# Gated masked cross-attention followed by a top-2 mixture-of-experts feed-forward

A Trainium2 kernel in raw Bass, and a series of changes to it. Each change is traced through the code, then its result is given.

The kernel first runs masked cross-attention over eight groups of 512 tokens with two buffer slots, picks two experts per token, and scatters the normalised rows into `sorted_rows` by indirect DMA. It then walks 71 tiles of 128 rows: the tensor engine computes gate, up and down products, and GpSimd adds the weighted rows into `out`. Weights and activations are split into float32r high and low parts, the high part by the scalar engine and the low part by the vector engine, and the weights of experts 1 to 7 are cut piece by piece during the first tiles unless `skewed` is set, in which case all are cut before them. The tile loop is pipelined: in turn j the tensor engine works on tile j and on the first layer of tile j + 1. Order comes from hand-placed semaphores and from each engine's queue; the Trainium skill's PSUM page states that the scalar and vector queues are strict FIFO and that matmuls complete in program order.

## The inputs

The reference program's inputs, by name, type and shape:

~~~text
x: float32 [4, 1024, 256]
ctx_1024: float32 [4, 77, 256]
_lenS2: int32 [4]
g_xattn: float32 [1]
g_ffn: float32 [1]
L0_xattn_W: float32 [256, 256]
L0_xattn_b: float32 [256]
L0_ffn_router_w: float32 [8, 256]
L0_ffn_w_gate: float32 [8, 512, 256]
L0_ffn_w_up: float32 [8, 512, 256]
L0_ffn_w_down: float32 [8, 256, 512]
~~~

## The kernel

This version passes the check below.

~~~python
import concourse.bass as bass
from concourse import mybir
from contextlib import ExitStack
F32 = mybir.dt.float32
F32R = mybir.dt.float32r
BF16 = mybir.dt.bfloat16
I32 = mybir.dt.int32
U32 = mybir.dt.uint32
ALU = mybir.AluOpType
ACT = mybir.ActivationFunctionType
AX = mybir.AxisListType
P = 128
BATCH, SEQ, D = 4, 1024, 256
CTX = 77
NE, HID, TOPK = 8, 512, 2
N = BATCH * SEQ
DC, HC = D // P, HID // P
G = 4
GROUPS = N // (G * P)
HALF = GROUPS // 2
NT = N // P
QT = SEQ // P
KR = 96
OW = D + NE
EPS = 1e-5
MASKED = -float(2 ** 100)
REGION = N + P
TILES = (TOPK * N - NE) // P + NE
SPARE = TILES - TOPK * N // P
ROW = D + 1 + NE
TOK, CW = D, D + 1
XR = 4
TURNS = (TILES - 2) // XR
DOWN = 2 * HID
HALVES, HW = DC, DOWN + HC // DC * D
PIECE = HALVES * HW // XR
EARLY = 6
def moe_flamingo(nc, x, xT, ctx_rows, ctxT, lens, g_x, g_f, w_rows, wT, b_row, b_col, router, weights, out):
    sorted_rows = nc.dram_tensor("sorted_rows", (NE * REGION + SPARE * P, ROW), F32, kind="Internal").ap()
    es = ExitStack()
    with es:
        def sb(name, shape, dt=F32, stack=es):
            return stack.enter_context(nc.sbuf_tensor(name, shape, dt))
        def pb(name, shape, stack):
            return stack.enter_context(nc.psum_tensor(name, shape, F32))
        def sem(name):
            return es.enter_context(nc.semaphore(name))
        ident = sb("ident", [P, P])
        gates = sb("gates", [P, 2])
        tile_expert = sb("tile_expert", [1, TILES], I32)
        tile_row = sb("tile_row", [1, TILES], I32)
        pad_row = sb("pad_row", [1, NE], I32)
        skewed = sb("skewed", [1, 1], I32)
        pad_tile = sb("pad_tile", [P, ROW])
        lo = ExitStack()
        raw = [sb(f"raw{h}", [P, NE, HW], F32, lo) for h in range(HALVES)]
        lo.close()
        w_low = [sb(f"w_low{h}", [P, NE * HW], F32R) for h in range(HALVES)]
        w_high0 = sb("w_high0", [P, NE * HW], F32R)
        a = ExitStack()
        xg = sb("xg", [P, 2, G, D], F32, a)
        x2 = sb("x2", [P, 2, G, D], F32, a)
        xTg = sb("xTg", [P, 2, DC, G * P], F32, a)
        pay = sb("pay", [P, 2, G, ROW], F32, a)
        kr = sb("kr", [KR, BATCH, D], F32, a)
        krT = sb("krT", [P, BATCH, DC, KR], F32, a)
        ctxT_sb = sb("ctxT_sb", [P, DC, BATCH * CTX], F32, a)
        w_sb = sb("w_sb", [P, DC, D], F32, a)
        wT_sb = sb("wT_sb", [P, DC, OW], F32, a)
        brow = sb("brow", [1, OW], F32, a)
        bcol = sb("bcol", [P, DC], F32, a)
        ones_row = sb("ones_row", [1, CTX], F32, a)
        vw = sb("vw", [CTX, BATCH, OW], F32, a)
        kst = sb("kst", [KR, BATCH, 6], F32, a)
        kmv = sb("kmv", [KR, BATCH, 2], F32, a)
        lens_i = sb("lens_i", [P, BATCH], I32, a)
        lens_f = sb("lens_f", [P, BATCH], F32, a)
        graw = sb("graw", [P, 2], F32, a)
        kpos = sb("kpos", [P, CTX], F32, a)
        qpos = sb("qpos", [P, QT], F32, a)
        kmask = sb("kmask", [P, BATCH * CTX], F32, a)
        qmask = sb("qmask", [P, NT], F32, a)
        tri = sb("tri", [P, P], BF16, a)
        ones = sb("ones", [P, P], BF16, a)
        iota_e = sb("iota_e", [P, NE], F32, a)
        region = sb("region", [P, NE], F32, a)
        tok = sb("tok", [P, NT], I32, a)
        st1 = sb("st1", [P, G, 6], F32, a)
        mv1 = sb("mv1", [P, G, 2], F32, a)
        sm = sb("sm", [P, 2, G, CTX], F32, a)
        mx = sb("mx", [P, G], F32, a)
        ve = sb("ve", [P, 2, 2 * G], F32, a)
        lnv = sb("lnv", [P, 2 * G], F32, a)
        rt0 = sb("rt0", [P, 2 * G], F32, a)
        rt0sq = sb("rt0sq", [P, 2 * G], F32, a)
        rt0v = sb("rt0v", [P, 2 * G], F32, a)
        rt0c = sb("rt0c", [P, 2 * G], F32, a)
        rt = sb("rt", [P, 2, 2 * G], F32, a)
        nb = sb("nb", [P, 2, G], F32, a)
        sr = sb("sr", [P, 2, G, NE], F32, a)
        ex = sb("ex", [P, 2, G, CTX], F32, a)
        rs = sb("rs", [P, 2, G], F32, a)
        eT = sb("eT", [CTX, G * P], F32, a)
        rg = sb("rg", [P, G], F32, a)
        rgt = sb("rgt", [P, G], F32, a)
        lg0 = sb("lg0", [P, G, NE], F32, a)
        lg1 = sb("lg1", [P, G, NE], F32, a)
        lg = sb("lg", [P, G, NE], F32, a)
        st2 = sb("st2", [P, G, 6], F32, a)
        mv2 = sb("mv2", [P, G, 2], F32, a)
        rstd2 = sb("rstd2", [P, 2, G], F32, a)
        nmr2 = sb("nmr2", [P, 2, G], F32, a)
        m8 = sb("m8", [P, G, NE], F32, a)
        mi = sb("mi", [P, G, NE], U32, a)
        oh = sb("oh", [P, TOPK, G, NE], F32, a)
        picks = sb("picks", [P, G, NE], BF16, a)
        npicks = sb("npicks", [P, NE], F32, a)
        carry = sb("carry", [P, NE], BF16, a)
        dl = sb("dl", [P, G], F32, a)
        ed = sb("ed", [P, G], F32, a)
        ed1 = sb("ed1", [P, G], F32, a)
        rw = sb("rw", [P, G], F32, a)
        wk = sb("wk", [P, TOPK, G], F32, a)
        cw = sb("cw", [P, TOPK, G, NE], F32, a)
        place = sb("place", [P, G, NE], F32, a)
        po = sb("po", [P, TOPK, G, NE], F32, a)
        slot = sb("slot", [P, 2, TOPK, G], I32, a)
        need = sb("need", [1, NE], F32, a)
        start = sb("start", [1, NE], F32, a)
        skew_f = sb("skew_f", [1, 1], F32, a)
        soon = sb("soon", [1, NE], F32, a)
        J = sb("J", [1, TILES], F32, a)
        cnt = sb("cnt", [1, NE], F32, a)
        nti = sb("nti", [1, NE], I32, a)
        nts = sb("nts", [1, NE], I32, a)
        ntf = sb("ntf", [1, NE], F32, a)
        cum = sb("cum", [1, NE], F32, a)
        one8 = sb("one8", [1, NE], F32, a)
        past = sb("past", [1, TILES, NE], F32, a)
        pastn = sb("pastn", [1, TILES, NE], F32, a)
        tex = sb("tex", [1, TILES], F32, a)
        before = sb("before", [1, TILES], F32, a)
        rel = sb("rel", [1, TILES], F32, a)
        rel128 = sb("rel128", [1, TILES], F32, a)
        S = pb("S", [P, 2, 512], a)
        ET = pb("ET", [P, 512], a)
        R = pb("R", [P, 512], a)
        O = pb("O", [P, G, 512], a)
        a.close()
        w_high = [w_high0, sb("w_high1", [P, NE * HW], F32R)]
        xt = sb("xt", [P, XR, ROW])
        xtT = sb("xtT", [P, 2, 2, D], F32R)
        hid = sb("hid", [P, 2, HID])
        hT = sb("hT", [P, 2, HID], F32R)
        y = sb("y", [P, 2, D])
        XT = pb("XT", [P, 2, 512], es)
        GT = pb("GT", [P, 512], es)
        UP = pb("UP", [P, 512], es)
        HT = pb("HT", [P, 512], es)
        Y = pb("Y", [P, 2, 512], es)
        kr_zeroed = sem("kr_zeroed")
        small_loaded = sem("small_loaded")
        pool_consts = sem("pool_consts")
        pads_ready = sem("pads_ready")
        setup_steps = sem("setup_steps")
        keys_centred = sem("keys_centred")
        krT_ready = sem("krT_ready")
        krT_copied = sem("krT_copied")
        wr_ready = sem("wr_ready")
        wr_copied = sem("wr_copied")
        vw_ready = sem("vw_ready")
        vw_copied = sem("vw_copied")
        gates_ready = sem("gates_ready")
        raw_loaded = sem("raw_loaded")
        raw_late = sem("raw_late")
        dve_steps = sem("dve_steps")
        var_ready = sem("var_ready")
        ln_ready = sem("ln_ready")
        rsqrt_ready = sem("rsqrt_ready")
        scores_ready = sem("scores_ready")
        scores_free = sem("scores_free")
        negmax_ready = sem("negmax_ready")
        exp_ready = sem("exp_ready")
        expT_ready = sem("expT_ready")
        expT_copied = sem("expT_copied")
        attn_ready = sem("attn_ready")
        attn_used = sem("attn_used")
        bias2_ready = sem("bias2_ready")
        rows_normed = sem("rows_normed")
        gap_ready = sem("gap_ready")
        gap_exp_ready = sem("gap_exp_ready")
        picks_ready = sem("picks_ready")
        ranks_ready = sem("ranks_ready")
        slots_ready = sem("slots_ready")
        counts_ready = sem("counts_ready")
        table_steps = sem("table_steps")
        tables_ready = sem("tables_ready")
        pads_written = sem("pads_written")
        tileT_ready = sem("tileT_ready")
        tile_high = sem("tile_high")
        tile_low = sem("tile_low")
        gate_ready = sem("gate_ready")
        silu_ready = sem("silu_ready")
        up_ready = sem("up_ready")
        hidden_ready = sem("hidden_ready")
        hiddenT_ready = sem("hiddenT_ready")
        hidden_high = sem("hidden_high")
        hidden_low = sem("hidden_low")
        down_ready = sem("down_ready")
        y_ready = sem("y_ready")
        y_added = sem("y_added")
        weight_high = sem("weight_high")
        weight_low = sem("weight_low")
        passed_sp = sem("passed_sp")
        passed_pool = sem("passed_pool")
        passed_dve = sem("passed_dve")
        x_loaded = [sem(f"x_loaded{i}") for i in range(2)]
        xT_loaded = [sem(f"xT_loaded{i}") for i in range(2)]
        x2_stored = [sem(f"x2_stored{i}") for i in range(2)]
        scattered = [sem(f"scattered{i}") for i in range(2)]
        tile_loaded = [sem(f"tile_loaded{i}") for i in range(XR)]
        SCATTERED0 = 16 * TOPK * G
        X2_STORED0 = 16
        Y_READY0 = 2
        Y_ADDED0 = 16 * 2
        SMALL = 16 * (BATCH + 9)
        STEPS = 26
        def turns(eng, turn):
            with eng.Fori(0, HALF - 1) as i:
                turn(2 * i, 0, i, 2)
                turn(2 * i + 1, 1, i, 2)
            turn(GROUPS - 2, 0, HALF - 1, 1)
            turn(GROUPS - 1, 1, HALF - 1, 0)
        block = es.enter_context(nc.Block())
        @block.sync
        def _(sp):
            x_v = x.rearrange("(n p) d -> p n d", p=P)
            out_v = out[0:N, :].rearrange("(n p) d -> p n d", p=P)
            xT_v = xT.rearrange("(c p) n -> p c n", p=P)
            def load_x(g, r):
                sp.dma_start(xg[:, r], x_v[:, bass.ds(g * G, G), :]).then_inc(x_loaded[r], 16)
            def load_xT(g, r):
                sp.dma_start(xTg[:, r], xT_v[:, :, bass.ds(g * (G * P), G * P)]).then_inc(xT_loaded[r], 16)
            def load_weights(e, done):
                for h in range(HALVES):
                    sp.dma_start(raw[h][:, bass.ds(e, 1), :].rearrange("p e n -> p (e n)"),
                                 weights[bass.ds(e, 1), :, h].rearrange("e p n -> p (e n)")).then_inc(done, 16)
            def small(dst, src):
                sp.dma_start(dst, src).then_inc(small_loaded, 16)
            sp.sem_inc(x2_stored[0], X2_STORED0)
            sp.sem_inc(x2_stored[1], X2_STORED0)
            sp.wait_ge(kr_zeroed, 1)
            small(kr[0:CTX, :, :], ctx_rows.rearrange("b k d -> k b d"))
            for b in range(BATCH):
                small(kr[CTX:CTX + NE, b, :], router)
            small(graw[:, 0:1], g_x.to_broadcast([P, 1]))
            small(graw[:, 1:2], g_f.to_broadcast([P, 1]))
            small(lens_i[:], lens.to_broadcast([P, BATCH]))
            small(w_sb[:], w_rows.rearrange("(c p) d -> p c d", p=P))
            small(bcol[:], b_col)
            small(ctxT_sb[:], ctxT.rearrange("(c p) k -> p c k", p=P))
            small(wT_sb[:, :, 0:D], wT.rearrange("(c p) d -> p c d", p=P))
            small(brow[0:1, 0:D], b_row)
            for g in range(2):
                load_x(g, g)
                load_xT(g, g)
            def turn(k, r, i, behind):
                if behind > 1:
                    sp.wait_ge(scores_ready, k + 1)
                    load_xT(k + 2, r)
                sp.wait_ge(attn_used, k + 1)
                sp.dma_start(out_v[:, bass.ds(k * G, G), :], x2[:, r]).then_inc(x2_stored[r], 16)
                if behind > 1:
                    load_x(k + 2, r)
                    load_weights(k, raw_loaded)
            turns(sp, turn)
            for e in range(EARLY, NE):
                load_weights(e, raw_late)
            sp.wait_ge(tables_ready, 1)
            for e in range(NE):
                at = sp.value_load(pad_row[0:1, e:e + 1], min_val=0, max_val=NE * REGION - P)
                sp.dma_start(sorted_rows[bass.ds(at, P), :], pad_tile[:]).then_inc(pads_written, 16)
            sp.wait_ge(pads_written, 16 * NE)
            for r in range(2):
                sp.wait_ge(scattered[r], SCATTERED0 + 16 * TOPK * G * HALF)
                sp.wait_ge(x2_stored[r], 16 * HALF + X2_STORED0)
            sp.wait_ge(y_added, Y_ADDED0)
            def load_tile(j, s):
                at = sp.value_load(tile_row[0:1, bass.ds(j, 1)], min_val=0,
                                   max_val=NE * REGION + (SPARE - 1) * P)
                sp.dma_start(xt[:, s], sorted_rows[bass.ds(at, P), :]).then_inc(tile_loaded[s], 16)
            for s in range(XR):
                load_tile(s, s)
            with sp.Fori(1, TILES // XR) as i:
                for s in range(XR):
                    sp.wait_ge(y_added, 16 * (XR * i + s - XR + 1) + Y_ADDED0)
                    load_tile(XR * i + s, s)
            for j in range(TILES // XR * XR, TILES):
                sp.wait_ge(y_added, 16 * (j - XR + 1) + Y_ADDED0)
                load_tile(j, j % XR)
            sp.wait_ge(y_added, 16 * TILES + Y_ADDED0)
        @block.gpsimd
        def _(pool):
            nc.gpsimd.memset(ident[:], 1.0)
            nc.gpsimd.memset(tri[:], 1.0)
            nc.gpsimd.memset(ones[:], 1.0)
            nc.gpsimd.memset(pad_tile[:], 0.0)
            nc.gpsimd.memset(one8[:], 1.0).then_inc(pool_consts, 1)
            pool.wait_ge(pool_consts, 1)
            nc.gpsimd.affine_select(out=ident[:], in_=ident[:], pattern=[[-1, P]], compare_op=ALU.is_equal,
                                    fill=0.0, base=0, channel_multiplier=1)
            nc.gpsimd.affine_select(out=tri[:], in_=tri[:], pattern=[[1, P]], compare_op=ALU.is_gt,
                                    fill=0.0, base=0, channel_multiplier=-1)
            for ramp, step, count, by_partition in ((kpos, 1, CTX, 0), (qpos, P, QT, 1), (iota_e, 1, NE, 0),
                                                    (region, REGION, NE, 0), (J, 1, TILES, 0), (tok, P, NT, 1),
                                                    (need, XR, NE, 0)):
                nc.gpsimd.iota(ramp[:], [[step, count]], base=1 if ramp is need else 0,
                               channel_multiplier=by_partition,
                               allow_small_or_imprecise_dtypes=True).then_inc(pool_consts, 1)
            nc.gpsimd.iota(pad_tile[:, TOK:TOK + 1].bitcast(I32), [[1, 1]], base=N,
                           channel_multiplier=1).then_inc(pads_ready, 1)
            pool.wait_ge(pads_ready, 1)
            spare = sorted_rows[NE * REGION:, :].rearrange("(k p) c -> p k c", p=P)
            for r, tiles in enumerate(((0, SPARE // 2), (SPARE // 2, SPARE))):
                count = tiles[1] - tiles[0]
                nc.gpsimd.dma_start(spare[:, tiles[0]:tiles[1], :],
                                    pad_tile[:].unsqueeze(1).to_broadcast([P, count, ROW])
                                    ).then_inc(scattered[r], SCATTERED0)
            nc.gpsimd.dma_start(out[N:N + P, :], pad_tile[:, 0:D]).then_inc(y_added, Y_ADDED0)
            def turn(k, r, i, behind):
                pool.wait_ge(rows_normed, k + 1)
                pool.wait_ge(slots_ready, k + 1)
                pool.sem_inc(passed_pool)
                for t in range(G):
                    for e in range(TOPK):
                        nc.gpsimd.indirect_dma_start(
                            out=sorted_rows,
                            out_offset=bass.IndirectOffsetOnAxis(ap=slot[:, r, e, t:t + 1], axis=0),
                            in_=pay[:, r, t, :], in_offset=None).then_inc(scattered[r], 16)
            turns(pool, turn)
            def add(j, s):
                pool.wait_ge(y_ready, j + 1 + Y_READY0)
                pool.wait_ge(y_added, 16 * j + Y_ADDED0)
                pool.sem_inc(passed_pool)
                nc.gpsimd.indirect_dma_start(
                    out=out, out_offset=bass.IndirectOffsetOnAxis(ap=xt[:, s, TOK:TOK + 1].bitcast(I32), axis=0),
                    in_=y[:, s % 2, :], in_offset=None, compute_op=ALU.add).then_inc(y_added, 16)
            with pool.Fori(0, TILES // XR) as i:
                for s in range(XR):
                    add(XR * i + s, s)
            for j in range(TILES // XR * XR, TILES):
                add(j, j % XR)
        @block.scalar
        def _(act):
            act.sem_inc(y_ready, Y_READY0)
            act.wait_ge(small_loaded, SMALL)
            nc.scalar.activation(gates[:], graw[:], ACT.Tanh).then_inc(gates_ready, 1)
            nc.scalar.preload_act_table_set("natural_log_exp_and_others")
            for b in range(BATCH):
                act.wait_ge(krT_ready, b + 1)
                nc.scalar.copy(krT[:, b], O[:, b, 0:DC * KR].rearrange("p (c k) -> p c k", c=DC)).then_inc(krT_copied, 1)
            act.wait_ge(wr_ready, 1)
            nc.scalar.copy(brow[0:1, D:OW], R[0:1, 0:NE])
            nc.scalar.copy(wT_sb[:, :, D:OW], ET[:, 0:DC * NE].rearrange("p (c k) -> p c k", c=DC)).then_inc(wr_copied, 1)
            for b in range(BATCH):
                act.wait_ge(vw_ready, b + 1)
                nc.scalar.copy(vw[:, b], O[0:CTX, b, 0:OW]).then_inc(vw_copied, 1)
            def inverse_sqrt(k, r):
                act.wait_ge(var_ready, k + 2)
                nc.scalar.activation(lnv[:], ve[:, r], ACT.Ln).then_inc(ln_ready, 1)
                act.wait_ge(ln_ready, k + 2)
                nc.scalar.activation(rt0[:], lnv[:], ACT.Exp, scale=-0.5).then_inc(rsqrt_ready, 1)
            def exponentials(g, q):
                act.wait_ge(negmax_ready, g + 1)
                for t in range(G):
                    last = nc.scalar.activation(ex[:, q, t], sm[:, q, t], ACT.Exp, bias=nb[:, q, t:t + 1],
                                                scale=rt[:, 1 - q, t:t + 1], accum_out=rs[:, q, t:t + 1])
                last.then_inc(exp_ready, 1)
            def copy_expT(g):
                act.wait_ge(expT_ready, g + 1)
                nc.scalar.copy(eT[:], ET[0:CTX, :]).then_inc(expT_copied, 1)
            inverse_sqrt(-1, 1)
            exponentials(0, 0)
            copy_expT(0)
            def turn(k, r, i, behind):
                def norm(t):
                    return nc.scalar.activation(pay[:, r, t, 0:D], x2[:, r, t], ACT.Identity,
                                                bias=nmr2[:, r, t:t + 1], scale=rstd2[:, r, t:t + 1])
                inverse_sqrt(k, r)
                if behind > 0:
                    exponentials(k + 1, 1 - r)
                act.wait_ge(gap_ready, k + 1)
                nc.scalar.activation(ed[:], dl[:], ACT.Exp).then_inc(gap_exp_ready, 1)
                act.wait_ge(bias2_ready, k + 1)
                act.wait_ge(scattered[r], 16 * TOPK * G * i + SCATTERED0)
                norm(0)
                norm(1)
                if behind > 0:
                    copy_expT(k + 1)
                norm(2)
                norm(3)
                nc.scalar.copy(pay[:, r, :, TOK].bitcast(I32), tok[:, bass.ds(k * G, G)]).then_inc(rows_normed, 1)
            turns(act, turn)
            def cut_high(e, h, at, size):
                return nc.scalar.copy(w_high[h][:, bass.ds(e * HW + at, size)],
                                      raw[h][:, bass.ds(e, 1), at:at + size].rearrange("p e n -> p (e n)"))
            def cut_all_high(e):
                for h in range(HALVES):
                    last = cut_high(e, h, 0, HW)
                last.then_inc(weight_high, 1)
            act.wait_ge(raw_loaded, 16 * HALVES * EARLY)
            cut_all_high(0)
            def tile_highs(j, s):
                act.wait_ge(tileT_ready, j + 1)
                nc.scalar.copy(xtT[:, s % 2, 0], XT[:, s % 2, 0:D]).then_inc(tile_high, 1)
            def silu(j, s):
                act.wait_ge(gate_ready, j + 1)
                nc.scalar.activation(hid[:, s % 2], GT[:], ACT.Silu).then_inc(silu_ready, 1)
            def hidden_highs(j):
                act.wait_ge(hiddenT_ready, j + 1)
                nc.scalar.copy(hT[:, 0], HT[:]).then_inc(hidden_high, 1)
            def weigh(j, s, e):
                act.wait_ge(down_ready, j + 1)
                act.wait_ge(y_added, 16 * (j - 1) + Y_ADDED0)
                nc.scalar.mul(y[:, s % 2], Y[:, s % 2, 0:D], xt[:, s, bass.ds(e + CW, 1)]).then_inc(y_ready, 1)
            act.wait_ge(tables_ready, 1)
            is_skewed = act.value_load(skewed[:], min_val=0, max_val=1)
            with act.If(is_skewed == 1):
                act.wait_ge(raw_late, 16 * HALVES * (NE - EARLY))
                for e in range(1, NE):
                    cut_all_high(e)
            tile_highs(0, 0)
            tile_highs(1, 1)
            silu(0, 0)
            def turn(j, s, after=2, piece_of=None):
                e = act.value_load(tile_expert[0:1, bass.ds(j, 1)], min_val=0, max_val=NE - 1)
                if after > 0:
                    silu(j + 1, s + 1)
                hidden_highs(j)
                if after > 1:
                    tile_highs(j + 2, s + 2)
                if piece_of is not None:
                    with act.If(is_skewed == 0):
                        cut_high(piece_of, s * PIECE // HW, s * PIECE % HW, PIECE).then_inc(weight_high, 1)
                weigh(j, s, e)
            with act.Fori(0, EARLY - 1) as i:
                for s in range(XR):
                    turn(XR * i + s, s, piece_of=i + 1)
            act.wait_ge(raw_late, 16 * HALVES * (NE - EARLY))
            with act.Fori(EARLY - 1, NE - 1) as i:
                for s in range(XR):
                    turn(XR * i + s, s, piece_of=i + 1)
            with act.Fori(NE - 1, TURNS) as i:
                for s in range(XR):
                    turn(XR * i + s, s)
            for j in range(TURNS * XR, TILES):
                turn(j, j % XR, TILES - 1 - j)
        @block.vector
        def _(dve):
            tt, ts, stt = nc.vector.tensor_tensor, nc.vector.tensor_scalar, nc.vector.scalar_tensor_tensor
            def per_expert(v):
                return v.unsqueeze(2).to_broadcast([P, G, NE])
            def per_tile(v):
                return v.unsqueeze(1).to_broadcast([P, G, NE])
            nc.vector.memset(kr[:], 0.0).then_inc(kr_zeroed, 1)
            nc.vector.memset(carry[:], 0.0)
            nc.vector.memset(ve[:], 1.0)
            nc.vector.memset(ones_row[:], 1.0).then_inc(setup_steps, 1)
            dve.wait_ge(setup_steps, 1)
            dve.wait_ge(small_loaded, SMALL)
            for b in range(BATCH):
                last = nc.vector.bn_stats(kst[:, b], kr[:, b])
            last.then_inc(setup_steps, 1)
            dve.wait_ge(setup_steps, 2)
            for b in range(BATCH):
                last = nc.vector.bn_aggr(kmv[:, b], kst[:, b])
            last.then_inc(setup_steps, 1)
            dve.wait_ge(setup_steps, 3)
            for b in range(BATCH):
                ts(kr[:, b], kr[:, b], kmv[:, b, 0:1], None, ALU.subtract).then_inc(keys_centred, 1)
            nc.vector.tensor_copy(lens_f[:], lens_i[:]).then_inc(setup_steps, 1)
            dve.wait_ge(setup_steps, 4)
            dve.wait_ge(pool_consts, 8)
            for b in range(BATCH):
                ts(kmask[:, b * CTX:(b + 1) * CTX], kpos[:], lens_f[:, b:b + 1], MASKED, ALU.is_ge, ALU.mult)
                last = ts(qmask[:, b * QT:(b + 1) * QT], qpos[:], lens_f[:, b:b + 1], None, ALU.is_ge)
            last.then_inc(setup_steps, 1)
            dve.wait_ge(setup_steps, 5)
            dve.wait_ge(gates_ready, 1)
            base = [0, 0]
            def mark(ins):
                base[1] += 1
                ins.then_inc(dve_steps, 1)
                return base[1]
            def after(step):
                dve.wait_ge(dve_steps, base[0] + step)
            def statistics(st, source):
                for t in range(G):
                    last = nc.vector.bn_stats(st[:, t], source[:, t])
                return last
            def aggregates(mv, st):
                dve.sem_inc(passed_dve)
                for t in range(G):
                    last = nc.vector.bn_aggr(mv[:, t], st[:, t])
                return last
            def variances(out_, mv):
                return ts(out_, mv[:, :, 1], EPS, float(D), ALU.add, ALU.mult)
            def masked_scores(g, q, b):
                dve.wait_ge(scores_ready, g + 1)
                for t in range(G):
                    last = stt(out=sm[:, q, t], in0=kmask[:, bass.ds(b * CTX, CTX)],
                               scalar=qmask[:, bass.ds(g * G + t, 1)],
                               in1=S[:, q, t * KR:t * KR + CTX], op0=ALU.mult, op1=ALU.add)
                return last
            def router_part(q):
                nc.vector.tensor_copy(
                    sr[:, q], S[:, q, 0:G * KR].rearrange("p (t k) -> p t k", t=G)[:, :, CTX:CTX + NE]
                ).then_inc(scores_free, 1)
            def refine(k, r):
                dve.wait_ge(rsqrt_ready, k + 2)
                after(mark(tt(out=rt0sq[:], in0=rt0[:], in1=rt0[:], op=ALU.mult)))
                after(mark(tt(out=rt0v[:], in0=rt0sq[:], in1=ve[:, r], op=ALU.mult)))
                after(mark(ts(rt0c[:], rt0v[:], -0.5, 1.5, ALU.mult, ALU.add)))
                return mark(tt(out=rt[:, r], in0=rt0c[:], in1=rt0[:], op=ALU.mult))
            def negated_maxima(q):
                stt(out=nb[:, q], in0=mx[:], scalar=-1.0, in1=rt[:, 1 - q, 0:G],
                    op0=ALU.mult, op1=ALU.mult).then_inc(negmax_ready, 1)
            dve.wait_ge(x_loaded[0], 16)
            after(mark(statistics(st1, xg[:, 0])))
            after(mark(aggregates(mv1, st1)))
            variances(ve[:, 1, 0:G], mv1).then_inc(var_ready, 1)
            scores0 = mark(masked_scores(0, 0, 0))
            router_part(0)
            after(scores0)
            nc.vector.tensor_reduce(mx[:], sm[:, 0], axis=AX.X, op=ALU.max)
            after(refine(-1, 1))
            negated_maxima(0)
            base[0] = base[1]
            first = base[0]
            def turn(k, r, i, behind):
                base[0], base[1] = k * STEPS + first, 0
                q, b1 = 1 - r, i + r
                dve.wait_ge(exp_ready, k + 1)
                inv = mark(nc.vector.reciprocal(rg[:], rs[:, r]))
                if behind > 0:
                    dve.wait_ge(x_loaded[q], 16 * (i + r) + 16)
                    stats1 = mark(statistics(st1, xg[:, q]))
                after(inv)
                factor = mark(ts(rgt[:], rg[:], gates[:, 0:1], None, ALU.mult))
                if behind > 0:
                    after(stats1)
                    moments1 = mark(aggregates(mv1, st1))
                after(factor)
                dve.wait_ge(x2_stored[r], 16 * i + X2_STORED0)
                dve.wait_ge(attn_ready, k + 1)
                tt(out=lg0[:], in0=O[:, :, D:OW], in1=per_expert(rgt[:]), op=ALU.mult)
                for t in range(G):
                    last = stt(out=x2[:, r, t], in0=O[:, t, 0:D], scalar=rgt[:, t:t + 1], in1=xg[:, r, t],
                               op0=ALU.mult, op1=ALU.add)
                last.then_inc(attn_used, 1)
                if behind > 0:
                    after(moments1)
                    variances(ve[:, r, 0:G], mv1)
                dve.wait_ge(attn_used, k + 1)
                stats2 = mark(statistics(st2, x2[:, r]))
                sums = mark(tt(out=lg1[:], in0=lg0[:], in1=sr[:, r], op=ALU.add))
                after(stats2)
                moments2 = mark(aggregates(mv2, st2))
                after(moments2)
                variances(ve[:, r, G:2 * G], mv2).then_inc(var_ready, 1)
                if behind > 0:
                    scores = mark(masked_scores(k + 1, q, b1))
                    router_part(q)
                    after(scores)
                    nc.vector.tensor_reduce(mx[:], sm[:, q], axis=AX.X, op=ALU.max)
                after(refine(k, r))
                if behind > 0:
                    negated_maxima(q)
                root = mark(ts(rstd2[:, r], rt[:, r, G:2 * G], float(D) ** 0.5, None, ALU.mult))
                after(root)
                logits = mark(tt(out=lg[:], in0=lg1[:], in1=per_expert(rstd2[:, r]), op=ALU.mult))
                stt(out=nmr2[:, r], in0=mv2[:, :, 0], scalar=-1.0, in1=rstd2[:, r],
                    op0=ALU.mult, op1=ALU.mult).then_inc(bias2_ready, 1)
                after(logits)
                dve.sem_inc(passed_dve)
                for t in range(G):
                    last = nc.vector.max(m8[:, t], lg[:, t])
                largest = mark(last)
                after(largest)
                tt(out=dl[:], in0=m8[:, :, 1], in1=m8[:, :, 0], op=ALU.subtract).then_inc(gap_ready, 1)
                for t in range(G):
                    last = nc.vector.max_index(mi[:, t], m8[:, t], lg[:, t])
                after(mark(last))
                for e in range(TOPK):
                    last = tt(out=oh[:, e], in0=per_tile(iota_e[:]), in1=per_expert(mi[:, :, e]), op=ALU.is_equal)
                after(mark(last))
                tt(out=picks[:], in0=oh[:, 0], in1=oh[:, 1], op=ALU.add).then_inc(picks_ready, 1)
                dve.wait_ge(gap_exp_ready, k + 1)
                above = mark(ts(ed1[:], ed[:], 1.0, None, ALU.add))
                dve.wait_ge(ranks_ready, k + 1)
                places = mark(tt(out=place[:], in0=R[:, 0:G * NE].rearrange("p (t e) -> p t e", t=G),
                                 in1=per_tile(region[:]), op=ALU.add))
                after(above)
                share = mark(nc.vector.reciprocal(rw[:], ed1[:]))
                after(places)
                for e in range(TOPK):
                    last = tt(out=po[:, e], in0=oh[:, e], in1=place[:], op=ALU.mult)
                own = mark(last)
                after(share)
                first_w = mark(ts(wk[:, 0], rw[:], gates[:, 1:2], None, ALU.mult))
                after(own)
                dve.wait_ge(scattered[r], 16 * TOPK * G * i + SCATTERED0)
                with nc.allow_low_precision(reason="whole numbers below 2**24, summed in float32"):
                    nc.vector.tensor_reduce(slot[:, r], po[:], axis=AX.X, op=ALU.add)
                after(first_w)
                second_w = mark(tt(out=wk[:, 1], in0=wk[:, 0], in1=ed[:], op=ALU.mult))
                dve.wait_ge(picks_ready, k + 1)
                counted = mark(nc.vector.tensor_reduce(npicks[:], picks[:].rearrange("p t e -> p e t"),
                                                       axis=AX.X, op=ALU.add))
                after(second_w)
                for e in range(TOPK):
                    last = tt(out=cw[:, e], in0=oh[:, e], in1=per_expert(wk[:, e]), op=ALU.mult)
                weighed = mark(last)
                after(counted)
                carried = mark(tt(out=carry[:], in0=carry[:], in1=npicks[:], op=ALU.add))
                after(weighed)
                tt(out=pay[:, r, :, CW:ROW], in0=cw[:, 0], in1=cw[:, 1], op=ALU.add).then_inc(slots_ready, 1)
                if behind > 0:
                    assert base[1] == STEPS, base[1]
            turns(dve, turn)
            done = [0]
            def step(ins):
                done[0] += 1
                ins.then_inc(table_steps, 1)
                dve.wait_ge(table_steps, done[0])
            dve.wait_ge(counts_ready, 1)
            nc.vector.tensor_copy(cnt[:], R[0:1, 0:NE])
            step(ts(nti[:], R[0:1, 0:NE], float(P - 1), None, ALU.add))
            tt(out=pad_row[:], in0=region[0:1, :], in1=cnt[:], op=ALU.add)
            step(nc.vector.tensor_single_scalar(nts[:], nti[:], P.bit_length() - 1, ALU.logical_shift_right))
            step(nc.vector.tensor_copy(ntf[:], nts[:]))
            step(nc.vector.tensor_tensor_scan(cum[:], one8[:], ntf[:], 0.0, ALU.mult, ALU.add))
            tt(out=start[:], in0=cum[:], in1=ntf[:], op=ALU.subtract)
            step(tt(out=past[:], in0=J[:].unsqueeze(2).to_broadcast([1, TILES, NE]),
                    in1=cum[:].unsqueeze(1).to_broadcast([1, TILES, NE]), op=ALU.is_ge))
            tt(out=soon[:], in0=start[:], in1=need[:], op=ALU.is_lt)
            nc.vector.tensor_reduce(tex[:], past[:], axis=AX.X, op=ALU.add)
            step(tt(out=pastn[:], in0=past[:], in1=ntf[:].unsqueeze(1).to_broadcast([1, TILES, NE]), op=ALU.mult))
            nc.vector.tensor_reduce(skew_f[:], soon[0:1, 1:NE], axis=AX.X, op=ALU.max)
            step(nc.vector.tensor_reduce(before[:], pastn[:], axis=AX.X, op=ALU.add))
            nc.vector.tensor_copy(skewed[:], skew_f[:])
            step(tt(out=rel[:], in0=J[:], in1=before[:], op=ALU.subtract))
            step(ts(rel128[:], rel[:], float(P), None, ALU.mult))
            ts(tile_expert[:], tex[:], float(NE - 1), None, ALU.min)
            stt(out=tile_row[:], in0=tex[:], scalar=float(REGION), in1=rel128[:],
                op0=ALU.mult, op1=ALU.add).then_inc(tables_ready, 1)
            def cut_low(e, h, at, size):
                return tt(out=w_low[h][:, bass.ds(e * HW + at, size)],
                          in0=raw[h][:, bass.ds(e, 1), at:at + size].rearrange("p e n -> p (e n)"),
                          in1=w_high[h][:, bass.ds(e * HW + at, size)].bitcast(F32), op=ALU.subtract)
            def cut_all_low(e):
                dve.wait_ge(weight_high, e + 1)
                for h in range(HALVES):
                    last = cut_low(e, h, 0, HW)
                last.then_inc(weight_low, 1)
            cut_all_low(0)
            def tile_lows(j, s):
                dve.wait_ge(tile_high, j + 1)
                tt(out=xtT[:, s % 2, 1], in0=XT[:, s % 2, 0:D], in1=xtT[:, s % 2, 0].bitcast(F32),
                   op=ALU.subtract).then_inc(tile_low, 1)
            def gate_up(j, s):
                dve.wait_ge(silu_ready, j + 1)
                dve.wait_ge(up_ready, j + 1)
                tt(out=hid[:, s % 2], in0=hid[:, s % 2], in1=UP[:], op=ALU.mult).then_inc(hidden_ready, 1)
            def hidden_lows(j):
                dve.wait_ge(hidden_high, j + 1)
                tt(out=hT[:, 1], in0=HT[:], in1=hT[:, 0].bitcast(F32), op=ALU.subtract).then_inc(hidden_low, 1)
            is_skewed = dve.value_load(skewed[:], min_val=0, max_val=1)
            with dve.If(is_skewed == 1):
                for e in range(1, NE):
                    cut_all_low(e)
            tile_lows(0, 0)
            tile_lows(1, 1)
            gate_up(0, 0)
            def turn(j, s, after=2, piece_of=None):
                hidden_lows(j)
                if after > 0:
                    gate_up(j + 1, s + 1)
                if after > 1:
                    tile_lows(j + 2, s + 2)
                if piece_of is not None:
                    with dve.If(is_skewed == 0):
                        dve.wait_ge(weight_high, j + 2)
                        last = cut_low(piece_of, s * PIECE // HW, s * PIECE % HW, PIECE)
                        if s == XR - 1:
                            last.then_inc(weight_low, 1)
            with dve.Fori(0, NE - 1) as i:
                for s in range(XR):
                    turn(XR * i + s, s, piece_of=i + 1)
            with dve.Fori(NE - 1, TURNS) as i:
                for s in range(XR):
                    turn(XR * i + s, s)
            for j in range(TURNS * XR, TILES):
                turn(j, j % XR, TILES - 1 - j)
        @block.tensor
        def _(pe):
            mm = nc.tensor.matmul
            pe.wait_ge(pool_consts, 2)
            for b in range(BATCH):
                pe.wait_ge(keys_centred, b + 1)
                for c in range(DC):
                    last = nc.tensor.transpose(O[:, b, c * KR:(c + 1) * KR], kr[:, b, c * P:(c + 1) * P],
                                               ident[0:KR, 0:KR])
                last.then_inc(krT_ready, 1)
            pe.wait_ge(krT_copied, BATCH)
            def scores(g, r, b):
                for t in range(G):
                    for c in range(DC):
                        last = mm(S[:, r, t * KR:(t + 1) * KR], xTg[:, r, c, t * P:(t + 1) * P],
                                  krT[:, bass.ds(b, 1), c, :].rearrange("p b k -> p (b k)"),
                                  start=(c == 0), stop=(c == DC - 1))
                last.then_inc(scores_ready, 1)
            pe.wait_ge(small_loaded, SMALL)
            routerT = krT[:, 0, :, CTX:CTX + NE]
            for dc in range(DC):
                for c in range(DC):
                    mm(ET[:, dc * NE:(dc + 1) * NE], w_sb[:, c, dc * P:(dc + 1) * P], routerT[:, c],
                       start=(c == 0), stop=(c == DC - 1))
            for c in range(DC):
                last = mm(R[0:1, 0:NE], bcol[:, c:c + 1], routerT[:, c], start=(c == 0), stop=(c == DC - 1))
            last.then_inc(wr_ready, 1)
            for g in range(2):
                pe.wait_ge(xT_loaded[g], 16)
                scores(g, g, 0)
            pe.wait_ge(wr_copied, 1)
            for b in range(BATCH):
                for c in range(DC):
                    mm(O[0:CTX, b, 0:OW], ctxT_sb[:, c, b * CTX:(b + 1) * CTX], wT_sb[:, c], start=(c == 0), stop=False)
                mm(O[0:CTX, b, 0:OW], ones_row[:], brow[:], start=False, stop=True).then_inc(vw_ready, 1)
            pe.wait_ge(vw_copied, BATCH)
            def transpose_exp(g, r):
                pe.wait_ge(exp_ready, g + 1)
                for t in range(G):
                    last = nc.tensor.transpose(ET[0:CTX, t * P:(t + 1) * P], ex[:, r, t], ident[:])
                last.then_inc(expT_ready, 1)
            def attention(g, b):
                pe.wait_ge(expT_copied, g + 1)
                for t in range(G):
                    last = mm(O[:, t, 0:OW], eT[:, t * P:(t + 1) * P],
                              vw[:, bass.ds(b, 1), :].rearrange("p b k -> p (b k)"), start=True, stop=True)
                last.then_inc(attn_ready, 1)
            transpose_exp(0, 0)
            attention(0, 0)
            def turn(k, r, i, behind):
                if behind > 0:
                    pe.wait_ge(expT_copied, k + 1)
                    transpose_exp(k + 1, 1 - r)
                if behind > 1:
                    pe.wait_ge(xT_loaded[r], 16 * i + 32)
                    pe.wait_ge(scores_free, k + 1)
                    scores(k + 2, r, i + 1)
                pe.wait_ge(picks_ready, k + 1)
                ranks = R[:, 0:G * NE].rearrange("p (t e) -> p t e", t=G)
                mm(ranks, ones[:], carry[:].unsqueeze(1).to_broadcast([P, G, NE]), start=True, stop=False)
                for t in range(G - 1):
                    mm(ranks[:, t + 1:G], ones[:], picks[:, t:t + 1].to_broadcast([P, G - 1 - t, NE]),
                       start=False, stop=False, skip_group_check=True)
                mm(ranks, tri[:], picks[:], start=False, stop=True).then_inc(ranks_ready, 1)
                if behind > 0:
                    pe.wait_ge(attn_used, k + 1)
                    attention(k + 1, i + r)
            turns(pe, turn)
            pe.wait_ge(slots_ready, GROUPS)
            mm(R[:, 0:NE], ones[:], carry[:], start=True, stop=True).then_inc(counts_ready, 1)
            def expert(j):
                return pe.value_load(tile_expert[0:1, bass.ds(j, 1)], min_val=0, max_val=NE - 1)
            def transpose_tile(s):
                for c in range(DC):
                    last = nc.tensor.transpose(XT[:, s % 2, c * P:(c + 1) * P], xt[:, s % XR, c * P:(c + 1) * P], ident[:])
                last.then_inc(tileT_ready, 1)
            parts = (w_high, w_low)
            HI_LO = ((0, 0), (0, 1), (1, 0))
            def first_layer(bank, s, e, k):
                for c in range(DC):
                    for n, (px, pw) in enumerate(HI_LO):
                        last = mm(bank[:], xtT[:, s % 2, px, c * P:(c + 1) * P],
                                  parts[pw][c][:, bass.ds(e * HW + k * HID, HID)],
                                  start=(c == 0 and n == 0), stop=(c == DC - 1 and n == 2))
                return last
            def gate(j, s, e):
                pe.wait_ge(tile_low, j + 1)
                pe.wait_ge(weight_low, e + 1)
                if not isinstance(j, int) or j > 0:
                    pe.wait_ge(silu_ready, j)
                first_layer(GT, s, e, 0).then_inc(gate_ready, 1)
            def up(j, s, e):
                if not isinstance(j, int) or j > 0:
                    pe.wait_ge(hidden_ready, j)
                first_layer(UP, s, e, 1).then_inc(up_ready, 1)
            def transpose_hidden(j, s):
                pe.wait_ge(hidden_ready, j + 1)
                for c in range(HC):
                    last = nc.tensor.transpose(HT[:, c * P:(c + 1) * P], hid[:, s % 2, c * P:(c + 1) * P], ident[:])
                last.then_inc(hiddenT_ready, 1)
            def down(j, s, e):
                pe.wait_ge(y_ready, j - 1 + Y_READY0)
                pe.wait_ge(hidden_high, j + 1)
                for px in range(2):
                    if px == 1:
                        pe.wait_ge(hidden_low, j + 1)
                    for c in range(HC):
                        for pw in range(2 - px):
                            last = mm(Y[:, s % 2, 0:D], hT[:, px, c * P:(c + 1) * P],
                                      parts[pw][c // (HC // DC)][:, bass.ds(e * HW + DOWN + c % (HC // DC) * D, D)],
                                      start=(px == 0 and c == 0 and pw == 0), stop=(px == 1 and c == HC - 1))
                last.then_inc(down_ready, 1)
            def turn(j, s, turns, after=2):
                e, e1 = expert(j), expert(j + 1) if after > 0 else None
                if after > 0:
                    gate(j + 1, s + 1, e1)
                transpose_hidden(j, s)
                if after > 0:
                    up(j + 1, s + 1, e1)
                if after > 1:
                    pe.wait_ge(tile_loaded[(s + 2) % XR], 16 * (turns + 1 + (s + 2) // XR))
                    pe.wait_ge(tile_low, j + 1)
                    transpose_tile(s + 2)
                down(j, s, e)
            pe.wait_ge(tables_ready, 1)
            e0 = expert(0)
            for j in range(2):
                pe.wait_ge(tile_loaded[j], 16)
                transpose_tile(j)
            gate(0, 0, e0)
            up(0, 0, e0)
            with pe.Fori(0, TURNS) as i:
                for s in range(XR):
                    turn(XR * i + s, s, i)
            for j in range(TURNS * XR, TILES):
                turn(j, j % XR, TURNS, TILES - 1 - j)
def kernel(x, ctx_1024, _lenS2, g_xattn, g_ffn, L0_xattn_W, L0_xattn_b, L0_ffn_router_w, L0_ffn_w_gate,
           L0_ffn_w_up, L0_ffn_w_down):
    import numpy as np
    import concourse.bacc as bacc
    from concourse.bass_utils import run_bass_kernel_spmd
    rows = np.asarray(x).reshape(N, D)
    ctx = np.asarray(ctx_1024)
    W = np.asarray(L0_xattn_W)
    b = np.asarray(L0_xattn_b)
    def by_chunk(w):
        e, rows_, cols = w.shape
        return w.reshape(e, rows_ // P, P, cols).transpose(0, 2, 1, 3)
    gate, up, down = (by_chunk(np.asarray(w).transpose(0, 2, 1)) for w in (L0_ffn_w_gate, L0_ffn_w_up, L0_ffn_w_down))
    weights = np.concatenate([np.stack([gate, up], axis=3).reshape(NE, P, HALVES, DOWN),
                              down.reshape(NE, P, HALVES, HW - DOWN)], axis=3)
    laid_out = {
        "x": rows, "xT": rows.T,
        "ctx_rows": ctx, "ctxT": ctx.reshape(BATCH * CTX, D).T,
        "lens": np.asarray(_lenS2).reshape(1, BATCH),
        "g_x": np.asarray(g_xattn).reshape(1, 1), "g_f": np.asarray(g_ffn).reshape(1, 1),
        "w_rows": W, "wT": W.T, "b_row": b.reshape(1, D), "b_col": b.reshape(DC, P).T,
        "router": np.asarray(L0_ffn_router_w), "weights": weights,
    }
    nc = bacc.Bacc("TRN2", target_bir_lowering=False, num_devices=1, dynamic_dma_scratch_size=4096)
    arrays, args = {}, []
    for name, a in laid_out.items():
        a = np.ascontiguousarray(a)
        arrays[f"in_{name}"] = a
        args.append(nc.dram_tensor(f"in_{name}", a.shape, mybir.dt.from_np(a.dtype), kind="ExternalInput").ap())
    args.append(nc.dram_tensor("out_rows", (N + P, D), F32, kind="ExternalOutput").ap())
    moe_flamingo(nc, *args)
    r = run_bass_kernel_spmd(nc, [arrays], core_ids=[0])
    return r.results[0]["out_rows"][:N].reshape(BATCH, SEQ, D)
~~~

## The check

Each version is built for the chip and then run in the instruction-level simulator with its race detector on. The run must end, and the outputs must be finite and agree with the reference within bounds. A version can fail by a data race (a PSUM bank conflict among them), a semaphore race, a deadlock, NaN or inf, wrong values, a read of memory that it has not written, or a refusal by the build. The simulator fills memory that was never written with NaN and refuses most reads of bytes that still belong to an earlier tile.

## Change 1, to the kernel above

~~~diff
--- before.py
+++ after.py
@@ -446,7 +446,7 @@
             with act.Fori(0, EARLY - 1) as i:
                 for s in range(XR):
                     turn(XR * i + s, s, piece_of=i + 1)
-            act.wait_ge(raw_late, 16 * HALVES * (NE - EARLY))
+            act.wait_ge(raw_late, 16 * (NE - EARLY))
             with act.Fori(EARLY - 1, NE - 1) as i:
                 for s in range(XR):
                     turn(XR * i + s, s, piece_of=i + 1)
@@ -609,7 +609,6 @@
                 after(share)
                 first_w = mark(ts(wk[:, 0], rw[:], gates[:, 1:2], None, ALU.mult))
                 after(own)
-                dve.wait_ge(scattered[r], 16 * TOPK * G * i + SCATTERED0)
                 with nc.allow_low_precision(reason="whole numbers below 2**24, summed in float32"):
                     nc.vector.tensor_reduce(slot[:, r], po[:], axis=AX.X, op=ALU.add)
                 after(first_w)
@@ -624,6 +623,7 @@
                 after(counted)
                 carried = mark(tt(out=carry[:], in0=carry[:], in1=npicks[:], op=ALU.add))
                 after(weighed)
+                dve.wait_ge(scattered[r], 16 * TOPK * G * i + SCATTERED0)
                 tt(out=pay[:, r, :, CW:ROW], in0=cw[:, 0], in1=cw[:, 1], op=ALU.add).then_inc(slots_ready, 1)
                 if behind > 0:
                     assert base[1] == STEPS, base[1]
~~~

The change lowers the scalar engine's second `raw_late` threshold to `16 * (NE - EARLY)` and moves the vector engine's `scattered[r]` wait from before the write of `slot` to before the write of `pay`. Two things are to be checked: whether every `raw` load for the last experts has landed before `cut_high` reads it, and whether earlier scatters have finished reading `slot[:, r]` before `tensor_reduce` rewrites it.

`load_weights(e, raw_late)` issues two loads each for experts 6 and 7, 64 counts in all on one semaphore. With `is_skewed` at 0, the scalar engine's only wait on it is now 32. The Trainium skill's DMA page states that counts of loads in flight on one semaphore mix, so 32 does not establish expert 6, and the pass with `piece_of` 7 has no wait of its own. That wait lies in the expert phase, behind all eight attention turns.

Eight indirect scatters per turn read `slot[:, r]`, each adding 16 to `scattered[r]`, which starts from `SCATTERED0` = 128. Turn 0 carries `scattered[0]` to 256. Turn 2 reuses r = 0 with i = 1, and its `tensor_reduce` now precedes the wait for 256; the vector engine has waited only for 128, in turn 0.

`gap_exp_ready` adds nothing, since the scalar engine raises it before its own `scattered[r]` wait, and `ranks_ready` comes from an engine that never waits on `scattered`. So `slot` is rewritten while turn 0's scatters may still read it, a data race met first.

Verdict: it fails with a data race.

Result: the version failed with a data race.

~~~text
RaceCondition: Single-core race (core 0)
WRITE(slot) without proper synchronization with prior op READ(slot) that updates scattered0 to 144, but this WRITE only waited on scattered0 >= 128.
Prior Instruction I-543 :  PL DMACopy out=[dt.float32@sorted_rows_set:[[265, 34688], [1, 265]]] in=[dt.float32@pay_set:[[2120, 128], [1, 265]], dt.int32@slot_set:[[16, 128], [1, 1]], R[Pool_last_index_541]] queue=qPoolDynamic mode=Copy oob_is_err=True cce_op=AluOpType.bypass single_packet=False ant_dge_precooked=False  update:S[scattered0]+=16
Current Instruction I-1798 : DVE TensorReduce wait:S[dve_steps]>=R[DVE_tmp_1795] out=[dt.int32@slot_set:[[16, 128], [1, 8]]] in=[dt.float32@po_set:[[64, 128], [8, 8], [1, 8]]] op=AluOpType.add axis=AxisListType.X 
~~~

## Change 2, to the kernel above

~~~diff
--- before.py
+++ after.py
@@ -314,7 +314,7 @@
             for ramp, step, count, by_partition in ((kpos, 1, CTX, 0), (qpos, P, QT, 1), (iota_e, 1, NE, 0),
                                                     (region, REGION, NE, 0), (J, 1, TILES, 0), (tok, P, NT, 1),
                                                     (need, XR, NE, 0)):
-                nc.gpsimd.iota(ramp[:], [[step, count]], base=1 if ramp is need else 0,
+                nc.gpsimd.iota(ramp[:], [[step, count]], base=2 if ramp is need else 0,
                                channel_multiplier=by_partition,
                                allow_small_or_imprecise_dtypes=True).then_inc(pool_consts, 1)
             nc.gpsimd.iota(pad_tile[:, TOK:TOK + 1].bitcast(I32), [[1, 1]], base=N,
@@ -669,7 +669,6 @@
                 tt(out=xtT[:, s % 2, 1], in0=XT[:, s % 2, 0:D], in1=xtT[:, s % 2, 0].bitcast(F32),
                    op=ALU.subtract).then_inc(tile_low, 1)
             def gate_up(j, s):
-                dve.wait_ge(silu_ready, j + 1)
                 dve.wait_ge(up_ready, j + 1)
                 tt(out=hid[:, s % 2], in0=hid[:, s % 2], in1=UP[:], op=ALU.mult).then_inc(hidden_ready, 1)
             def hidden_lows(j):
@@ -681,6 +680,7 @@
                     cut_all_low(e)
             tile_lows(0, 0)
             tile_lows(1, 1)
+            dve.wait_ge(silu_ready, 1)
             gate_up(0, 0)
             def turn(j, s, after=2, piece_of=None):
                 hidden_lows(j)
@@ -789,13 +789,8 @@
                 return last
             def gate(j, s, e):
                 pe.wait_ge(tile_low, j + 1)
-                pe.wait_ge(weight_low, e + 1)
-                if not isinstance(j, int) or j > 0:
-                    pe.wait_ge(silu_ready, j)
                 first_layer(GT, s, e, 0).then_inc(gate_ready, 1)
             def up(j, s, e):
-                if not isinstance(j, int) or j > 0:
-                    pe.wait_ge(hidden_ready, j)
                 first_layer(UP, s, e, 1).then_inc(up_ready, 1)
             def transpose_hidden(j, s):
                 pe.wait_ge(hidden_ready, j + 1)
@@ -803,19 +798,15 @@
                     last = nc.tensor.transpose(HT[:, c * P:(c + 1) * P], hid[:, s % 2, c * P:(c + 1) * P], ident[:])
                 last.then_inc(hiddenT_ready, 1)
             def down(j, s, e):
-                pe.wait_ge(y_ready, j - 1 + Y_READY0)
-                pe.wait_ge(hidden_high, j + 1)
+                pe.wait_ge(hidden_low, j + 1)
                 for px in range(2):
-                    if px == 1:
-                        pe.wait_ge(hidden_low, j + 1)
                     for c in range(HC):
                         for pw in range(2 - px):
                             last = mm(Y[:, s % 2, 0:D], hT[:, px, c * P:(c + 1) * P],
                                       parts[pw][c // (HC // DC)][:, bass.ds(e * HW + DOWN + c % (HC // DC) * D, D)],
                                       start=(px == 0 and c == 0 and pw == 0), stop=(px == 1 and c == HC - 1))
                 last.then_inc(down_ready, 1)
-            def turn(j, s, turns, after=2):
-                e, e1 = expert(j), expert(j + 1) if after > 0 else None
+            def turn(j, s, turns, e, e1, after=2):
                 if after > 0:
                     gate(j + 1, s + 1, e1)
                 transpose_hidden(j, s)
@@ -823,9 +814,10 @@
                     up(j + 1, s + 1, e1)
                 if after > 1:
                     pe.wait_ge(tile_loaded[(s + 2) % XR], 16 * (turns + 1 + (s + 2) // XR))
-                    pe.wait_ge(tile_low, j + 1)
                     transpose_tile(s + 2)
+                e2 = expert(j + 2) if after > 1 else None
                 down(j, s, e)
+                return e1, e2
             pe.wait_ge(tables_ready, 1)
             e0 = expert(0)
             for j in range(2):
@@ -834,10 +826,12 @@
             gate(0, 0, e0)
             up(0, 0, e0)
             with pe.Fori(0, TURNS) as i:
+                e, e1 = expert(XR * i), expert(XR * i + 1)
                 for s in range(XR):
-                    turn(XR * i + s, s, i)
+                    e, e1 = turn(XR * i + s, s, i, e, e1)
+            e, e1 = expert(TURNS * XR), expert(TURNS * XR + 1)
             for j in range(TURNS * XR, TILES):
-                turn(j, j % XR, TURNS, TILES - 1 - j)
+                e, e1 = turn(j, j % XR, TURNS, e, e1, TILES - 1 - j)
 def kernel(x, ctx_1024, _lenS2, g_xattn, g_ffn, L0_xattn_W, L0_xattn_b, L0_ffn_router_w, L0_ffn_w_gate,
            L0_ffn_w_up, L0_ffn_w_down):
     import numpy as np
~~~

The change raises the base of `need`, removes waits from `gate_up`, `gate`, `up`, `down` and the tensor `turn`, adds one `silu_ready` wait before `gate_up(0, 0)`, and carries expert registers between turns. Two things are to be checked: whether `w_low` is complete for each expert when `gate` reads it, and whether `silu` has read `GT` before the next `gate` overwrites it, first tiles included.

For experts e of 1 to 7, `need` is now 4e + 2. If any `start` is smaller, `skewed` is set and `cut_all_low` finishes every expert before `tile_lows(0, 0)`. Otherwise expert e's last piece is cut in vector turn 4e - 1, ahead of `tile_lows` for tile 4e + 2, and its first tile is no earlier than that. So `tile_low` at j + 1 covers `w_low`.

From tile 2 on, `tile_lows(j)` follows a `hidden_high` wait that stands behind `silu` of tile j - 1. Tile 1 is handled by the prologue: `tile_lows(0, 0)` and `tile_lows(1, 1)` come before `dve.wait_ge(silu_ready, 1)` and need only `tile_high` at 2. The scalar engine issues both `tile_highs` before `silu(0, 0)`.

`tile_low` can therefore be 2 while `silu(0, 0)` is unfinished. After `gate(0, 0, e0)` and `up(0, 0, e0)`, turn 0's `gate(j + 1, s + 1, e1)` waits for that 2 alone and writes `GT`, one full 2 KiB bank, while `silu(0, 0)` may be reading it. The Trainium skill's PSUM page makes this a bank collision.

Verdict: it fails with a data race.

Result: the version failed with a data race.

~~~text
PsumBankConflict: PSUM bank conflict (core 0): Activation READ(GT) and the earlier PE WRITE(GT) both use PSUM bank 2, partitions 0-31, and nothing orders them: the earlier instruction is PE instruction #217 and engine Activation is only synchronized with PE instructions through #205. Two engines may not access one 2048-byte PSUM bank within the same 32-partition quadrant at the same time, reads included and whether or not their bytes overlap (here partitions 0-127 on PE and 0-127 on Activation): the bank is one single-ported RAM per partition and the hardware does not arbitrate. On trn2 the NEFF runs to completion and NRT reports TRAINIUM_NC_ERROR_TYPE_PSUM_COLLISION (NRT_EXEC_COMPLETED_WITH_ERR, code 1004), a colliding read can return corrupted data and a colliding Activation or DVE write is mostly dropped; measured for every pairing of a PE write, an Activation read or write and a DVE read or write in one block, clean across quadrants and across banks. Order the two with a semaphore wait, or put them on different banks. (neuron-cc's scheduler fences such pairs, in a pass concourse does not run; Tile serializes the accesses to each PSUM bank.)
[cut]
~~~

## Change 3, to the kernel above

~~~diff
--- before.py
+++ after.py
@@ -314,7 +314,7 @@
             for ramp, step, count, by_partition in ((kpos, 1, CTX, 0), (qpos, P, QT, 1), (iota_e, 1, NE, 0),
                                                     (region, REGION, NE, 0), (J, 1, TILES, 0), (tok, P, NT, 1),
                                                     (need, XR, NE, 0)):
-                nc.gpsimd.iota(ramp[:], [[step, count]], base=1 if ramp is need else 0,
+                nc.gpsimd.iota(ramp[:], [[step, count]], base=2 if ramp is need else 0,
                                channel_multiplier=by_partition,
                                allow_small_or_imprecise_dtypes=True).then_inc(pool_consts, 1)
             nc.gpsimd.iota(pad_tile[:, TOK:TOK + 1].bitcast(I32), [[1, 1]], base=N,
@@ -669,7 +669,6 @@
                 tt(out=xtT[:, s % 2, 1], in0=XT[:, s % 2, 0:D], in1=xtT[:, s % 2, 0].bitcast(F32),
                    op=ALU.subtract).then_inc(tile_low, 1)
             def gate_up(j, s):
-                dve.wait_ge(silu_ready, j + 1)
                 dve.wait_ge(up_ready, j + 1)
                 tt(out=hid[:, s % 2], in0=hid[:, s % 2], in1=UP[:], op=ALU.mult).then_inc(hidden_ready, 1)
             def hidden_lows(j):
@@ -680,8 +679,9 @@
                 for e in range(1, NE):
                     cut_all_low(e)
             tile_lows(0, 0)
+            dve.wait_ge(silu_ready, 1)
+            gate_up(0, 0)
             tile_lows(1, 1)
-            gate_up(0, 0)
             def turn(j, s, after=2, piece_of=None):
                 hidden_lows(j)
                 if after > 0:
@@ -803,11 +803,8 @@
                     last = nc.tensor.transpose(HT[:, c * P:(c + 1) * P], hid[:, s % 2, c * P:(c + 1) * P], ident[:])
                 last.then_inc(hiddenT_ready, 1)
             def down(j, s, e):
-                pe.wait_ge(y_ready, j - 1 + Y_READY0)
-                pe.wait_ge(hidden_high, j + 1)
+                pe.wait_ge(hidden_low, j + 1)
                 for px in range(2):
-                    if px == 1:
-                        pe.wait_ge(hidden_low, j + 1)
                     for c in range(HC):
                         for pw in range(2 - px):
                             last = mm(Y[:, s % 2, 0:D], hT[:, px, c * P:(c + 1) * P],
@@ -823,9 +820,10 @@
                     up(j + 1, s + 1, e1)
                 if after > 1:
                     pe.wait_ge(tile_loaded[(s + 2) % XR], 16 * (turns + 1 + (s + 2) // XR))
-                    pe.wait_ge(tile_low, j + 1)
                     transpose_tile(s + 2)
+                e2 = expert(j + 2) if after > 1 else None
                 down(j, s, e)
+                return e1, e2
             pe.wait_ge(tables_ready, 1)
             e0 = expert(0)
             for j in range(2):
~~~

The change raises the base of `need`, runs `gate_up(0, 0)` before `tile_lows(1, 1)` with one `silu_ready` wait, drops several waits, and makes `down` wait on `hidden_low` alone. Two things are to be checked: whether `silu` has written `hid` before every `gate_up` reads it, and whether `weigh` has read `Y[:, s % 2]` before `down` overwrites it.

`dve.wait_ge(silu_ready, 1)` stands directly before `gate_up(0, 0)`, and `silu(0, 0)` raises that semaphore to 1. `silu(0, 0)` needs `gate(0, 0, e0)`, which needs `tile_low` at 1 from `tile_lows(0, 0)`, issued ahead of the wait, so no circle forms. In turn j, `gate_up(j + 1, s + 1)` follows `hidden_lows(j)`, which waits for `hidden_high` at j + 1. The scalar turn issues `silu(j + 1, s + 1)` before `hidden_highs(j)`, so FIFO order means `hid` is written.

`weigh(j - 2)` closes scalar turn j - 2, and `hidden_highs(j)` stands two turns later in the same queue. `hidden_lows(j)` waits for it, so `hidden_low` at j + 1 comes after `Y[:, s % 2]` was read, and after both halves of `hT` were written. Tiles 0 and 1 have no earlier `weigh`.

The dropped `tile_low` wait at j + 1 is weaker than the j + 2 that `gate` takes in the same turn. The larger `need` only widens the skewed case, and `expert(j + 2)` reads at most index 70 of 71.

Verdict: it passes the check.

Result: the version passed the check.

## Change 4, on top of change 3

~~~diff
--- before.py
+++ after.py
@@ -789,13 +789,8 @@
                 return last
             def gate(j, s, e):
                 pe.wait_ge(tile_low, j + 1)
-                pe.wait_ge(weight_low, e + 1)
-                if not isinstance(j, int) or j > 0:
-                    pe.wait_ge(silu_ready, j)
                 first_layer(GT, s, e, 0).then_inc(gate_ready, 1)
             def up(j, s, e):
-                if not isinstance(j, int) or j > 0:
-                    pe.wait_ge(hidden_ready, j)
                 first_layer(UP, s, e, 1).then_inc(up_ready, 1)
             def transpose_hidden(j, s):
                 pe.wait_ge(hidden_ready, j + 1)
@@ -811,8 +806,7 @@
                                       parts[pw][c // (HC // DC)][:, bass.ds(e * HW + DOWN + c % (HC // DC) * D, D)],
                                       start=(px == 0 and c == 0 and pw == 0), stop=(px == 1 and c == HC - 1))
                 last.then_inc(down_ready, 1)
-            def turn(j, s, turns, after=2):
-                e, e1 = expert(j), expert(j + 1) if after > 0 else None
+            def turn(j, s, turns, e, e1, after=2):
                 if after > 0:
                     gate(j + 1, s + 1, e1)
                 transpose_hidden(j, s)
@@ -832,10 +826,12 @@
             gate(0, 0, e0)
             up(0, 0, e0)
             with pe.Fori(0, TURNS) as i:
+                e, e1 = expert(XR * i), expert(XR * i + 1)
                 for s in range(XR):
-                    turn(XR * i + s, s, i)
+                    e, e1 = turn(XR * i + s, s, i, e, e1)
+            e, e1 = expert(TURNS * XR), expert(TURNS * XR + 1)
             for j in range(TURNS * XR, TILES):
-                turn(j, j % XR, TURNS, TILES - 1 - j)
+                e, e1 = turn(j, j % XR, TURNS, e, e1, TILES - 1 - j)
 def kernel(x, ctx_1024, _lenS2, g_xattn, g_ffn, L0_xattn_W, L0_xattn_b, L0_ffn_router_w, L0_ffn_w_gate,
            L0_ffn_w_up, L0_ffn_w_down):
     import numpy as np
~~~

The change removes the `weight_low` and `silu_ready` waits from `gate` and the `hidden_ready` wait from `up`, and passes expert registers from turn to turn. Two things are to be checked: whether `tile_low` at `j + 1` implies that tile `j`'s expert is fully cut into `w_low`, and whether it also implies that `silu` has read `GT` for the preceding tile, tile 0 included.

In the version it starts from, `need` is 4e + 2 for expert e. A smaller `start` sets `skewed`, and then `cut_all_low` runs for all experts before `tile_lows(0, 0)`. Otherwise pieces of expert e are cut in vector turns 4e - 4 to 4e - 1, and the next `tile_lows`, in turn 4e, is for tile 4e + 2. No tile of e is earlier, so the FIFO vector queue makes `tile_low` at j + 1 follow the last `cut_low`. Expert 0 is cut before the prologue.

For tile 1, `tile_lows(1, 1)` stands behind `dve.wait_ge(silu_ready, 1)` and `gate_up(0, 0)`, so `tile_low` at 2 means `silu(0, 0)` has read `GT`. For j of 2 or more, `tile_lows(j)` follows `hidden_lows(j - 2)`, whose `hidden_high` count comes after `silu(j - 1)` in the scalar queue. Tile 0 has no predecessor.

`up(j + 1)` follows `transpose_hidden(j, s)`, which waits for `hidden_ready` at j + 1, raised by the reader of `UP`. The carried registers restart at `expert(XR * i)` and `expert(TURNS * XR)`, so each turn gets its own tile's expert.

Verdict: it passes the check.

Result: the version passed the check.

## Change 5, to the kernel above

~~~diff
--- before.py
+++ after.py
@@ -803,11 +803,8 @@
                     last = nc.tensor.transpose(HT[:, c * P:(c + 1) * P], hid[:, s % 2, c * P:(c + 1) * P], ident[:])
                 last.then_inc(hiddenT_ready, 1)
             def down(j, s, e):
-                pe.wait_ge(y_ready, j - 1 + Y_READY0)
-                pe.wait_ge(hidden_high, j + 1)
+                pe.wait_ge(hidden_low, j + 1)
                 for px in range(2):
-                    if px == 1:
-                        pe.wait_ge(hidden_low, j + 1)
                     for c in range(HC):
                         for pw in range(2 - px):
                             last = mm(Y[:, s % 2, 0:D], hT[:, px, c * P:(c + 1) * P],
~~~

The change replaces the `y_ready`, `hidden_high` and later `hidden_low` waits in `down` with a single `hidden_low` wait at its start. Two things are to be checked: whether `hidden_low` at `j + 1` implies that `weigh` has read `Y[:, s % 2]` for tile `j - 2`, and whether it implies that `hidden_highs` has written `hT[:, 0]` for tile `j`.

`down` for tile j reuses the `Y` bank of tile j - 2, whose reader is `weigh` in scalar turn j - 2. The vector engine raises `hidden_low` to j + 1 in `hidden_lows(j)`, after waiting for `hidden_high` at j + 1. The scalar engine raises that in `hidden_highs(j)`, in turn j, behind the `weigh` that closes turns j - 2 and j - 1. The scalar queue is strict FIFO, so the read of `Y[:, s % 2]` has ended. For tiles 0 and 1 the old wait was met by the initial `Y_READY0` = 2 and ordered nothing.

`hidden_highs(j)` is the write of `hT[:, 0]`, and `hidden_lows(j)` reads it back before writing `hT[:, 1]`. One wait for `hidden_low` at j + 1 therefore covers both halves for both values of `px`.

The wait can be met: `transpose_hidden(j, s)` and `gate(j + 1, s + 1, e1)` come earlier in the same tensor turn, and scalar turn j - 1 needs no later `down` than that of tile j - 1. The price is a later start of the `px == 0` products.

Verdict: it passes the check.

Result: the version passed the check.

## Change 6, on top of change 4

~~~diff
--- before.py
+++ after.py
@@ -798,8 +798,11 @@
                     last = nc.tensor.transpose(HT[:, c * P:(c + 1) * P], hid[:, s % 2, c * P:(c + 1) * P], ident[:])
                 last.then_inc(hiddenT_ready, 1)
             def down(j, s, e):
-                pe.wait_ge(hidden_low, j + 1)
+                pe.wait_ge(y_ready, j - 1 + Y_READY0)
+                pe.wait_ge(hidden_high, j + 1)
                 for px in range(2):
+                    if px == 1:
+                        pe.wait_ge(hidden_low, j + 1)
                     for c in range(HC):
                         for pw in range(2 - px):
                             last = mm(Y[:, s % 2, 0:D], hT[:, px, c * P:(c + 1) * P],
~~~

The change has `down` wait on `y_ready` and `hidden_high` at its start, and on `hidden_low` only before the `px == 1` products. Two things are to be checked: whether the scalar engine can bring `y_ready` to `j - 1 + Y_READY0` without needing this `down`, and whether each half of `hT` and the reused `Y[:, s % 2]` are covered by a wait before the matmuls that use them.

`y_ready` starts at `Y_READY0` = 2 and `weigh` for tile m raises it to m + 3, so the wait for j + 1 asks for `weigh(j - 2)`. That needs `down_ready` at j - 1, given by `down` of tile j - 2, and `y_added` at 16(j - 3) + 32, the additions through tile j - 4. Those additions need `weigh` of tiles already passed. The gate, hidden transpose and tile transpose that scalar turn j - 2 waits for were all issued before this `down`. Tiles 0 and 1 pass on the initial 2.

The reuse of `Y[:, s % 2]` is covered by that same count, since the two slots are separate 2 KiB banks and tile j - 2 was the last user. The `px == 0` products read `hT[:, 0]`, written by `hidden_highs(j)`, which `hidden_high` at j + 1 establishes. The `px == 1` products read `hT[:, 1]`, and `hidden_low` at j + 1 is waited for just before them.

`transpose_hidden` of tile j + 1 stands after that `hidden_low` wait, so `HT` has been read by both engines. `gate` relies on `tile_low`, not on `down`.

Verdict: it passes the check.

Result: the version passed the check.

## Change 7, to the kernel above

~~~diff
--- before.py
+++ after.py
@@ -669,7 +669,6 @@
                 tt(out=xtT[:, s % 2, 1], in0=XT[:, s % 2, 0:D], in1=xtT[:, s % 2, 0].bitcast(F32),
                    op=ALU.subtract).then_inc(tile_low, 1)
             def gate_up(j, s):
-                dve.wait_ge(silu_ready, j + 1)
                 dve.wait_ge(up_ready, j + 1)
                 tt(out=hid[:, s % 2], in0=hid[:, s % 2], in1=UP[:], op=ALU.mult).then_inc(hidden_ready, 1)
             def hidden_lows(j):
~~~

The change removes the `silu_ready` wait from `gate_up`, which keeps its `up_ready` wait. Two things are to be checked: whether the `hidden_high` wait in `hidden_lows(j)` ensures that `silu` for tile `j + 1` has written `hid` before `gate_up(j + 1, s + 1)` reads it, and whether `silu(0, 0)` has written `hid` before `gate_up(0, 0)` reads it.

In turn j the vector engine runs `hidden_lows(j)`, which waits for `hidden_high` at j + 1, and then `gate_up(j + 1, s + 1)`. The scalar turn j issues `silu(j + 1, s + 1)` before `hidden_highs(j)`. The scalar queue is strict FIFO, so `hidden_high` at j + 1 comes after `silu` wrote `hid` for tile j + 1. From tile 1 on, the removed wait repeated what this order already gives.

Tile 0 has no `hidden_lows` in front. The vector prologue is `tile_lows(0, 0)`, `tile_lows(1, 1)`, `gate_up(0, 0)`, and its only waits on scalar work here are for `tile_high` at 1 and 2. The scalar engine issues `tile_highs(0, 0)`, `tile_highs(1, 1)` and only then `silu(0, 0)`, so `tile_high` at 2 says nothing of it.

The remaining wait is `up_ready` at 1. The tensor engine raises it after `gate(0, 0, e0)` and `up(0, 0, e0)`, and for j = 0 neither waits for `silu_ready`. `gate_up(0, 0)` can therefore read `hid[:, 0]` before `silu(0, 0)` writes it, a data race.

Verdict: it fails with a data race.

Result: the version failed with a data race.

~~~text
RaceCondition: Single-core race (core 0)
READ(hid) without proper synchronization with prior op WRITE(hid) which is Activation instruction #122, but this READ is only synchronized with Activation instructions through #121.
Prior Instruction I-906 : ACT Activation wait:S[gate_ready]>=1 out=[dt.float32@hid_set:[[1024, 128], [1, 512]]] in=[dt.float32@GT_set:[[512, 128], [1, 512]], 0, 1, 0] func=ActivationFunctionType.Silu  update:S[silu_ready]++1
Current Instruction I-2270 : DVE TensorTensor wait:S[up_ready]>=1 out=[dt.float32@hid_set:[[1024, 128], [1, 512]]] in=[dt.float32@hid_set:[[1024, 128], [1, 512]], dt.float32@UP_set:[[512, 128], [1, 512]]] op=AluOpType.mult  update:S[hidden_ready]++1
~~~
